# A change to a kernel

A Trainium2 kernel in raw Bass. Each change is traced through the code before it is run; then its result is given, and at the end why.

## The inputs

The reference program's inputs, by name, type and shape:

~~~text
x: float32 [32, 64, 256]
ctx_1024: float32 [32, 64, 128]
pos_1xS: int32 [1, 64]
mask_BxS_ik0: int32 [32, 64]
L0_xattn_ln_in_w: float32 [256]
L0_xattn_ln_post_attn_w: float32 [256]
L0_xattn_ln_post_cross_w: float32 [256]
L0_xattn_v_qkv: float32 [256, 768]
L0_xattn_l_qkv: float32 [256, 768]
L0_xattn_v_dense: float32 [256, 256]
L0_xattn_l_dense: float32 [256, 256]
L0_xattn_cq_w: float32 [256, 128]
L0_xattn_ckv_w: float32 [128, 256]
L0_xattn_cdense_w: float32 [128, 256]
L0_xattn_v_gate: float32 [256, 688]
L0_xattn_v_up: float32 [256, 688]
L0_xattn_v_down: float32 [688, 256]
L0_xattn_l_gate: float32 [256, 688]
L0_xattn_l_up: float32 [256, 688]
L0_xattn_l_down: float32 [688, 256]
L1_xattn_W_mem: float32 [256, 128]
L1_xattn_W_gate: float32 [256, 512]
L1_xattn_b_gate: float32 [256]
L1_xattn_norm_w: float32 [256]
~~~

## The kernel

This version passes the check below. Parts that the changes do not touch are left out, as marked.

~~~python
from contextlib import ExitStack
import numpy as np
import concourse.bass as bass
from concourse import mybir
F32 = mybir.dt.float32
F32R = mybir.dt.float32r
BF16 = mybir.dt.bfloat16
I32 = mybir.dt.int32
ALU = mybir.AluOpType
ACT = mybir.ActivationFunctionType
AX = mybir.AxisListType
P = 128
BATCH, SEQ, H = 32, 64, 256
NH, HD = 16, 16
CC, CHD = 128, 8
INTER = 688
N_TOK = BATCH * SEQ
TILES = 2
GT = TILES * P
GROUPS = N_TOK // GT
HC = H // P
NJ = 6
JW = -(-INTER // NJ)
JWS = [min(JW, INTER - j * JW) for j in range(NJ)]
PAIRS = NH // 2
EPS = 1e-6
NEG = -1.0e30
C_ID, C_ST, C_H16, C_H8, C_CAUS, C_BLK, C_ROPE, C_IOTA, C_END = np.cumsum(
    [0, P, SEQ, 4, 8, SEQ, P, 2 * HD, 1]).tolist()
# ... lines 30 to 45 left out
def xattn_kernel(nc, d, out):
    ctx = ExitStack()
    with ctx:
        def sb(name, shape, dt=F32):
            return ctx.enter_context(nc.sbuf_tensor(name, shape, dt))
        def sem(name):
# ... lines 52 to 58 stand in the diff
        w_cdense = sb("w_cdense", [P, H])
# ... lines 60 to 62 left out
        w_norm = sb("w_norm", [P, H])
        ln = sb("ln", [P, 3, HC])
        cst = sb("cst", [P, C_END])
        ident = cst[:, C_ID:C_ID + P]
# ... lines 67 to 74 stand in the diff
        route_t = sb("route_t", [P, 2, TILES * GROUPS])
        pow_eps = sb("pow_eps", [P, 2])
        x_sb = sb("x_sb", [P, TILES, H])
        xT = sb("xT", [P, HC, GT])
        xs = [[sb(f"xs_{e}{s}", [P, HC, GT], F32R) for s in ("hi", "lo")] for e in "vl"]
# ... lines 80 to 82 left out
        rstd = sb("rstd", [P, 4, TILES])
# ... lines 84 to 105 stand in the diff
        mp = [sb(f"mp{t}", [P, 2 * H]) for t in range(TILES)]
        mw = [sb(f"mw{t}", [P, P]) for t in range(TILES)]
# ... lines 108 to 115 stand in the diff
        Z = [ctx.enter_context(nc.psum_tensor(f"z_ps{t}", [P, 512], F32)) for t in range(TILES)]
        B = [ctx.enter_context(nc.psum_tensor(f"b_ps{t}", [P, 512], F32)) for t in range(TILES)]
# ... lines 118 to 129 stand in the diff
        def tl(n, t):
# ... lines 131 to 173 stand in the diff
            def load_xT(n):
# ... lines 175 to 185 left out
            def load_ctx_b(n):
                if not first(n):
                    sp.wait_ge(S["mem_ps"], tl(n, 1) - 2)
                sp.dma_start(ctxT_b[:, :], d["ctxT"][:, bass.ds(n * GT, GT)]).then_inc(S["ld_cb"], 16)
# ... lines 190 to 203 stand in the diff
            load_xT(1)
# ... lines 205 to 219 left out
        def _(act):
            for c in range(HC):
                act.dma_start(w_cq[:, c, :], d["L0_xattn_cq_w"][c * P:(c + 1) * P, :]).then_inc(S["ld_wa"], 16)
                for e, k in enumerate("vl"):
                    act.dma_start(w_dense[:, c, e, :], d[f"L0_xattn_{k}_dense"][c * P:(c + 1) * P, :]).then_inc(S["ld_wa"], 16)
            act.dma_start(w_ckv[:, :], d["L0_xattn_ckv_w"]).then_inc(S["ld_wa"], 16)
# ... lines 226 to 251 stand in the diff
                v = Y[t][:, 0:H].rearrange("p (a e k) -> p a e k", e=2, k=HD)
                for b in range(2):
                    rows = slice(b * SEQ, (b + 1) * SEQ)
                    for e in range(2):
                        act.activation(vb[t][e * SEQ:(e + 1) * SEQ, b, :, e, 0:HD], v[rows, :, e, :], ACT.Copy,
                                       scale=rstd[rows, 0, t:t + 1]).then_inc(S["vb_ready"], 1)
            def qkT(n, t):
                act.wait_ge(S["q_ps"], tl(n, t))
                act.activation(qT[t][:, :, :], Z[t][:, :].rearrange("p (g q) -> p g q", g=4), ACT.Copy).then_inc(S["qT_ready"], 1)
# ... lines 261 to 275 left out
            def cproj(n, t):
                act.wait_ge(S["ckv_ps"], tl(n, t))
                for b in range(2):
                    rows = slice(b * SEQ, (b + 1) * SEQ)
                    act.activation(qkz[t][rows, 2:4, b * SEQ:(b + 1) * SEQ],
                                   X[t][rows, 0:CC].rearrange("p (g c) -> p g c", g=2), ACT.Copy).then_inc(S["ck_ev"], 1)
                v = X[t][:, CC:2 * CC].rearrange("p (a e k) -> p a e k", e=2, k=CHD)
# ... lines 283 to 289 stand in the diff
            def cscore(n, t):
                act.wait_ge(S["csub"], tl(n, t))
                act.activation(E[t][:, :], E[t][:, :], ACT.Exp, scale=CHD ** -0.5).then_inc(S["cexp"], 1)
            def cprobT(n, t):
# ... lines 294 to 301 left out
            def miT(n, t):
                act.wait_ge(S["miT_ps"], n + 1)
                if not first(n):
                    act.wait_ge(S["gu_ps"], NJ * n)
                act.activation(ms[1][0][:, :, :], B[0][:, :].rearrange("p (c q) -> p c q", c=HC), ACT.Copy).then_inc(S["mh_ready"], 1)
# ... lines 307 to 314 stand in the diff
            def mem(n, t):
                act.wait_ge(S["mem_ps"], tl(n, t))
                act.activation(mp[t][:, :], B[t][:, :], ACT.Copy).then_inc(S["mem_ready"], 1)
            def mscore(n, t):
# ... lines 319 to 327 left out
            def gate(n, t):
                act.wait_ge(S["zb_ready"], tl(n, t))
                act.activation(z[t][:, :], z[t][:, :], ACT.Tanh, scale=0.5).then_inc(S["tz_ready"], 1)
                act.wait_ge(S["fused_ready"], tl(n, t))
# ... lines 332 to 338 stand in the diff
            dve.tensor_copy(ident_h[:, :], ident).then_inc(S["cst_ready"], 1)
# ... lines 340 to 346 stand in the diff
            dve.tensor_tensor(pos_f[:, 2, :], pos_f[:, 0, :], pos_f[:, 1, :], ALU.add).then_inc(S["pos_step"], 1)
            dve.wait_ge(S["pos_step"], 3)
            dve.tensor_scalar(pos_f[:, 0, :], pos_f[:, 2, :], 0.0, float(SEQ - 1), ALU.max, ALU.min).then_inc(S["pos_step"], 1)
# ... lines 350 to 355 left out
            dve.tensor_scalar(route_t[:, 1, :], Z[1][:, 0:TILES * GROUPS], -1.0, 1.0, ALU.mult, ALU.add).then_inc(S["route_t_ready"], 1)
            dve.wait_ge(S["ld_ln"], 16)
# ... lines 358 to 373 stand in the diff
                if not first(n):
# ... lines 375 to 379 left out
                def table(a, b):
                    return rope_r[:, t, a:b].unsqueeze(1).to_broadcast([P, 2 * NH, b - a])
# ... lines 382 to 395 stand in the diff
                dve.tensor_reduce(mx[:, t, :], s, AX.X, ALU.max).then_inc(max_ready, 1)
                dve.wait_ge(max_ready, tl(n, t))
                dve.tensor_tensor(E[t][:, :].rearrange("p (h k) -> p h k", k=SEQ), s,
                                  mx[:, t, :].unsqueeze(2).to_broadcast([P, NH, SEQ]), ALU.subtract).then_inc(sub_ready, 1)
            def score(n, t):
# ... lines 401 to 424 left out
            def cproj(n, t):
                dve.wait_ge(S["cq_ps"], tl(n, t))
                dve.wait_ge(S["r2"], tl(n, t))
                for b in range(2):
                    rows = slice(b * SEQ, (b + 1) * SEQ)
                    dve.tensor_scalar(qkz[t][rows, 0:2, b * SEQ:(b + 1) * SEQ],
                                      Y[t][rows, 0:CC].rearrange("p (g c) -> p g c", g=2),
# ... lines 432 to 438 stand in the diff
                dve.wait_ge(S["cpT_psy"], tl(n, t))
                dve.tensor_copy(pT[t][:, 4:8, :], Y[t].rearrange("p (a q) -> p a q", a=4)).then_inc(S["cpT_ready"], 1)
            def cpv(n, t):
                normed(t, n, CHD, S["cpv_ps"], S["crec"], S["catt_ready"])
            def cdense(n, t):
# ... lines 444 to 446 left out
                dve.tensor_tensor(h2[t][:, :], X[t][:, 0:H], h1[t][:, :], ALU.add).then_inc(S["h2_ready"], 1)
            def miT(n, t):
# ... lines 449 to 463 stand in the diff
                if not first(n):
                    dve.wait_ge(S["out_ready"], tl(n, t) - 2)
                routed_add(h3[t][:, :], B[t], h2[t][:, :], n, t, S["h3a"], S["h3_ready"])
            def mscore(n, t):
# ... lines 468 to 475 left out
            def gate(n, t):
                dve.wait_ge(S["gate_ps"], tl(n, t))
                if n is not None and t == 0:
                    dve.wait_ge(S["ld_rest"], 16 * 2)
                dve.tensor_tensor(z[t][:, :], B[t][:, 0:H], b_gate[:, :], ALU.add).then_inc(S["zb_ready"], 1)
                dve.wait_ge(S["tz_ready"], tl(n, t))
                dve.scalar_tensor_tensor(out=z[t][:, :], in0=z[t][:, :], scalar=1.0, in1=mc[t][:, 0:H],
                                         op0=ALU.add, op1=ALU.mult).then_inc(S["gm_ready"], 1)
                dve.wait_ge(S["gm_ready"], tl(n, t))
                dve.scalar_tensor_tensor(out=h3[t][:, :], in0=z[t][:, :], scalar=0.5, in1=h3[t][:, :],
                                         op0=ALU.mult, op1=ALU.add).then_inc(S["fused_ready"], 1)
# ... lines 487 to 504 stand in the diff
            pool.memset(pow_eps[:, 1:2], EPS).then_inc(S["small_ready"], 1)
            pool.memset(ones[:, :], 1.0).then_inc(S["small_ready"], 1)
# ... lines 507 to 549 stand in the diff
                for b in range(2):
                    rows = slice(b * SEQ, (b + 1) * SEQ)
                    pool.tensor_tensor(qkz[t][rows, :, b * SEQ:(b + 1) * SEQ],
# ... lines 553 to 558 stand in the diff
                inv_rms(2, t, n, S["ss2"], S["r3v"], S["r3"])
                pool.wait_ge(S["r3"], tl(n, t))
                if not first(n):
# ... lines 562 to 571 stand in the diff
                (sh, sl), (mh, ml) = stationary, moving
                pe.matmul(o, sh, mh, start=start, stop=False)
                pe.matmul(o, sh, ml, start=False, stop=False)
                return pe.matmul(o, sl, mh, start=False, stop=stop)
# ... lines 576 to 580 left out
            for i in range(TILES * GROUPS):
                last = pe.matmul(Z[1][:, i:i + 1], route[0:1, i * P:(i + 1) * P], ones[:, :], start=True, stop=True)
# ... lines 583 to 592 stand in the diff
# ... lines 593 to 597 left out
            def turn(n, t, groups, q_ps, k_ps):
                for g in range(groups):
# ... lines 600 to 606 stand in the diff
                pe.wait_ge(S["vb_ready"], 4 * tl(n, t))
                turn(n, t, 4, S["q_ps"], S["k_ps"])
            def score(n, t):
# ... lines 610 to 623 left out
# ... lines 624 to 640 stand in the diff
                    last = pe.transpose(Y[t][:, c * P:(c + 1) * P], att[t][:, c * P:(c + 1) * P], ident)
                last.then_inc(S["attT_ps"], 1)
            def dense(n, t):
# ... lines 644 to 663 left out
            def cqkT(n, t):
                pe.wait_ge(S["cq_ev"], 2 * tl(n, t))
                pe.wait_ge(S["ck_ev"], 2 * tl(n, t))
                turn(n, t, 2, S["cQ_ps"], S["cK_ps"])
# ... lines 668 to 674 left out
            def cprobT(n, t):
                pe.wait_ge(S["cexp"], tl(n, t))
                turn_probs(t, S["cpT_psx"], S["cpT_psy"])
# ... lines 678 to 684 stand in the diff
            def cdense(n, t):
                pe.wait_ge(S["cattT_ready"], tl(n, t))
                pe.matmul(X[t][:, 0:H], attT[t][:, 0, :], w_cdense[:, :], start=True, stop=True).then_inc(S["cdense_ps"], 1)
            def miT(n, t):
                if not first(n):
                    pe.wait_ge(S["out_ready"], 2 * n)
                for t in range(TILES):
                    pe.wait_ge(S["mi_ready"], tl(n, t))
                    for c in range(HC):
                        last = pe.transpose(B[0][:, c * GT + t * P:c * GT + (t + 1) * P], mi[t][:, c * P:(c + 1) * P], ident)
# ... lines 695 to 703 stand in the diff
                    for e in range(2):
                        for c in range(HC):
                            last = split_product(bank[0:w, g * GT:(g + 1) * GT],
                                                 [w_gu[s][:, g, e, c, j * JW:j * JW + w] for s in range(2)],
                                                 [ms[e][s][:, c, :] for s in range(2)],
                                                 start=(e == 0 and c == 0), stop=(e == 1 and c == HC - 1))
# ... lines 710 to 721 stand in the diff
                for c in range(HC):
                    last = pe.transpose(B[t][:, c * P:(c + 1) * P], h3[t][:, c * P:(c + 1) * P], ident)
# ... lines 724 to 729 stand in the diff
# ... lines 730 to 732 left out
            def mscore(n, t):
# ... lines 734 to 764 left out
        types=a["mask_BxS_ik0"].reshape(1, N_TOK), pos=a["pos_1xS"],
        W_memT=a["L1_xattn_W_mem"].T, W_gateT=a["L1_xattn_W_gate"].T, b_gate=a["L1_xattn_b_gate"], w_norm=a["L1_xattn_norm_w"],
        ln=np.stack(norms).reshape(3 * HC, P).T, consts=shape_constants(),
# ... lines 768 to 778 left out
~~~

## The check

Each version is built for the chip and then run in the instruction-level simulator with its race detector on. The run must end, and the outputs must be finite and agree with the reference within bounds. A version can fail by a data race, a semaphore race, a deadlock, NaN or inf, wrong values, a read of memory that it has not written, or a refusal by the build. The simulator fills memory that was never written with NaN and refuses most reads of bytes that still belong to an earlier tile. The race detector takes semaphore waits and drains, with what follows from them, as order. Queue order serves between TensorE's matmuls and transposes, except in the row-tile case below; on another engine it does not order a compute instruction's write after an earlier compute instruction's read, whatever the distance. It also counts as data races, when nothing orders them, two engines on one PSUM bank and 32-partition quadrant, reads included; two matmuls from different row tiles of one tiling mode into one bank and quadrant; and two Pool instructions in which different Q7 cores both read or both write the same 16 partitions, the cores being counted from each operand's start partition. A wait on an engine's compute instruction covers its earlier compute instructions. Most reads of SBUF or PSUM bytes last written under another tensor's name are refused, padding included.

## Change 1, to the kernel above

~~~diff
--- before.py
+++ after.py
@@ -52,7 +52,7 @@
             return ctx.enter_context(nc.semaphore(name))
         w_qkv = [sb(f"w_qkv_{s}", [P, 2, HC, 3 * H], F32R) for s in ("hi", "lo")]
         w_gu = [sb(f"w_gu_{s}", [P, 2, 2, HC, INTER], F32R) for s in ("hi", "lo")]
-        w_down = sb("w_down", [JW, NJ, 2, H])
+        w_down = [sb(f"w_down_{s}", [JW, NJ, 2, H], F32R) for s in ("hi", "lo")]
         w_dense = sb("w_dense", [P, HC, 2, H])
         w_cq = sb("w_cq", [P, HC, CC])
         w_ckv = sb("w_ckv", [P, 2 * CC])
@@ -67,8 +67,6 @@
         ident_h = sb("ident_h", [P, P], BF16)
         causal_h = sb("causal_h", [P, 8, SEQ], BF16)
         block_h = sb("block_h", [P, P], BF16)
-        pos_i = sb("pos_i", [SEQ, P], I32)
-        pos_f = sb("pos_f", [SEQ, 3, P])
         rope = sb("rope", [P, 2 * HD])
         route = sb("route", [P, N_TOK], BF16)
         ones = sb("ones", [1, 1], BF16)
@@ -84,22 +82,21 @@
         rope_r = sb("rope_r", [P, TILES, 2 * HD])
         qkz = [sb(f"qkz{t}", [P, 8, P]) for t in range(TILES)]
         qT = [sb(f"qT{t}", [P, 4, P]) for t in range(TILES)]
+        kc = [sb(f"kc{t}", [P, 4 * SEQ]) for t in range(TILES)]
         kT = [sb(f"kT{t}", [P, 16 * SEQ]) for t in range(TILES)]
         E = [sb(f"E{t}", [P, NH * SEQ]) for t in range(TILES)]
-        pT = [sb(f"pT{t}", [P, PAIRS, P]) for t in range(TILES)]
+        pT = [kT[t][:, :].rearrange("p (a q) -> p a q", a=PAIRS) for t in range(TILES)]
         vb = [sb(f"vb{t}", [P, 2, PAIRS, 2, HD + 1]) for t in range(TILES)]
-        cvb = [sb(f"cvb{t}", [P, 2, PAIRS, 2, CHD + 1]) for t in range(TILES)]
         mx = sb("mx", [P, TILES, NH])
         rec = sb("rec", [P, TILES, NH])
         att = [sb(f"att{t}", [P, H]) for t in range(TILES)]
         attT = [sb(f"attT{t}", [P, HC, P]) for t in range(TILES)]
         h1 = [sb(f"h1_{t}", [P, H]) for t in range(TILES)]
-        h1T = [sb(f"h1T{t}", [P, HC, P]) for t in range(TILES)]
+        h1T = attT
         h2 = [sb(f"h2_{t}", [P, H]) for t in range(TILES)]
-        mi = [sb(f"mi{t}", [P, H]) for t in range(TILES)]
         ms = [[sb(f"ms_{e}{s}", [P, HC, GT], F32R) for s in ("hi", "lo")] for e in "vl"]
         th = [sb(f"th{k}", [P, GT]) for k in range(2)]
-        hid = sb("hid", [P, NJ, GT])
+        hid = [sb(f"hid_{s}", [P, NJ, GT], F32R) for s in ("hi", "lo")]
         h3 = [sb(f"h3_{t}", [P, H]) for t in range(TILES)]
         h3T = [sb(f"h3T{t}", [P, HC, P]) for t in range(TILES)]
         ctxT_b = sb("ctxT_b", [P, GT])
@@ -108,8 +105,10 @@
         mwT = [sb(f"mwT{t}", [P, P]) for t in range(TILES)]
         mm = sb("mm", [P, TILES, 4])
         mc = [sb(f"mc{t}", [P, 2 * H]) for t in range(TILES)]
+        mi = [mc[t][:, 0:H] for t in range(TILES)]
         z = [sb(f"z{t}", [P, H]) for t in range(TILES)]
-        res = [sb(f"res{t}", [P, H]) for t in range(TILES)]
+        pos_i = h3[0][0:SEQ, 0:P].bitcast(I32)
+        pos_f = mp[0][0:SEQ, 0:3 * P].rearrange("p (a s) -> p a s", a=3)
         xy = [ctx.enter_context(nc.psum_tensor(f"xy{t}", [P, 2, 512], F32)) for t in range(TILES)]
         X = [xy[t][:, 0, :] for t in range(TILES)]
         Y = [xy[t][:, 1, :] for t in range(TILES)]
@@ -118,12 +117,12 @@
         names = """ld_cst ld_pos ld_types ld_ln ld_bias ld_wa ld_wb ld_x ld_xT ld_ca ld_cb ld_rest
             cst_ready pos_step hot_ready rope_ps rope_ready zeroed type_step route_ready route_ps route_t_ready small_ready
             wsplit_hi wsplit_lo cq_ready
-            xh_ready xl_ready xv_ready xs_ready ssx r1v r1 roper
-            qk_ps v_ps rope_a rope_b qkz_ready vb_ready q_ps k_ps qT_ready kT_ready s_ps max_ready sub_ready exp_ready
+            xh_ready xl_ready xv_hi xv_lo xs_hi xs_lo ssx r1v r1 roper
+            qk_ps v_ps rope_a rope_b qkz_ready vb_ready q_ps k_ps qT_ready kc_ready kT_ready s_ps max_ready sub_ready exp_ready
             pT_psx pT_psy pT_readyx pT_ready pv_ps rec_ready att_ready attT_ps attT_ready dense_ps h1a h1_ready ss1 r2v r2
-            h1T_ps h1T_ready cq_ps ckv_ps cq_ev ck_ev cvb_ready cQ_ps cK_ps cqT_ready ckT_ready cs_ps cmax csub cexp
+            h1T_ps h1T_ready cq_ps ckv_ps cq_ev ck_ev cvb_ready cQ_ps cK_ps cqT_ready ckc_ready ckT_ready cs_ps cmax csub cexp
             cpT_psx cpT_psy cpT_readyx cpT_ready cpv_ps crec catt_ready cattT_ps cattT_ready cdense_ps h2_ready ss2 r3v r3 mi_ready
-            miT_ps mh_ready ml_ready mv_ready ms_ready gu_ps th_ready gt_ready hid_ready down_ps h3a h3_ready h3T_ps h3T_ready
+            miT_ps mh_ready ml_ready mv_hi mv_lo ms_hi ms_lo gu_ps th_ready gt_ready hid_ready hid_hi hid_lo down_ps h3a h3_ready h3T_ps h3T_ready
             mem_ps mem_ready ms_ps mmax mmaxs mexp mrec mw_ready mwT_ps mwT_ready mc_ps mc_ready gate_ps zb_ready tz_ready gm_ready
             fused_ready ss4 r4v r4 out_ready""".split()
         S = {n: sem(n) for n in names}
@@ -131,43 +130,64 @@
             return 2 * n + t + 1
         def first(n):
             return isinstance(n, int) and n == 0
-        stage = [E[0][:, :], E[1][:, :], pT[0][:].rearrange("p a b -> p (a b)"), pT[1][:].rearrange("p a b -> p (a b)")]
+        stage = [E[0][:, :], E[1][:, :], kT[0][:, :], kT[1][:, :]]
         split = []
         for e, k in enumerate("vl"):
             for c in range(HC):
-                split.append((d[f"L0_xattn_{k}_qkv"][c * P:(c + 1) * P, :], (0, c), w_qkv[0][:, e, c, :], w_qkv[1][:, e, c, :], 3 * H))
+                split.append((d[f"L0_xattn_{k}_qkv"][c * P:(c + 1) * P, :], (0, c), w_qkv[0][:, e, c, :], w_qkv[1][:, e, c, :], P, 3 * H))
         for g, nm in enumerate(("gate", "up")):
             for e, k in enumerate("vl"):
                 for c in range(HC):
-                    split.append((d[f"L0_xattn_{k}_{nm}"][c * P:(c + 1) * P, :], (2, c), w_gu[0][:, g, e, c, :], w_gu[1][:, g, e, c, :], INTER))
+                    split.append((d[f"L0_xattn_{k}_{nm}"][c * P:(c + 1) * P, :], (2, c), w_gu[0][:, g, e, c, :], w_gu[1][:, g, e, c, :], P, INTER))
+        N_QKV = 2 * HC
+        for e, k in enumerate("vl"):
+            for j in range(0, NJ, 3):
+                if j + 3 < NJ:
+                    split.append((d[f"L0_xattn_{k}_down"][j * JW:(j + 3) * JW, :].rearrange("(j p) n -> p j n", p=JW), None,
+                                  w_down[0][:, j:j + 3, e, :], w_down[1][:, j:j + 3, e, :], JW, 3 * H))
+                else:
+                    split.append((d[f"L0_xattn_{k}_down"][j * JW:(j + 2) * JW, :].rearrange("(j p) n -> p j n", p=JW), None,
+                                  w_down[0][:, j:j + 2, e, :], w_down[1][:, j:j + 2, e, :], JW, 2 * H))
+                    split.append((d[f"L0_xattn_{k}_down"][(j + 2) * JW:INTER, :], None,
+                                  w_down[0][0:JWS[-1], j + 2, e, :], w_down[1][0:JWS[-1], j + 2, e, :], JWS[-1], H))
         NSTAGE = len(stage)
+        def staged(k):
+            _, _, hi, _, rows, cols = split[k]
+            raw = stage[k % NSTAGE][0:rows, 0:cols]
+            return raw if len(hi.shape) == 2 else raw.rearrange("p (j n) -> p j n", n=H)
         stored = [sem(f"stored{t}") for t in range(TILES)]
         wload = [sem(f"wload{k}") for k in range(NSTAGE)]
-        def order(a, b):
-            A, Bs = a is not None, b is not None
-            def both(name):
-                return [(name, a, 0), (name, a, 1)] if A else []
-            def bt(name, *tiles):
-                return [(name, b, t) for t in tiles] if Bs else []
-            steps = []
-            steps += [("xsplit", a, 0)] if A else []
-            steps += bt("miT", 0) + bt("mlp", 0) + bt("mlp", 1)
-            steps += both("qkv") + bt("mlp", 2) + both("rope") + both("qkT") + bt("mlp", 3) + both("score") + bt("mlp", 4)
-            steps += both("probT") + bt("mlp", 5) + both("pv") + bt("down", 0) + both("ctxT") + bt("down", 1) + both("dense")
-            steps += bt("h3T", 0, 1) + both("h1T") + bt("mem", 0, 1) + both("cproj") + bt("mscore", 0, 1) + both("cqkT")
-            steps += bt("attnT", 0, 1) + both("cscore") + bt("mc", 0, 1) + both("cprobT") + bt("gate", 0, 1)
-            steps += both("cpv") + both("cctxT") + both("cdense")
-            return steps
+        def order(a, b, more):
+            def A(*steps):
+                return [(name, a, t) for name, t in steps] if a is not None else []
+            def B(*steps):
+                return [(name, b, t) for name, t in steps] if b is not None else []
+            def mlp(*js):
+                return B(*[x for j in js for x in (("mlp", j), ("hid", j))])
+            def nxt(*steps):
+                return [(name, a + 1, t) for name, t in steps] if more else []
+            return (A(("qkv", 0)) + B(("miT", 0)) + A(("rope", 0), ("qkv", 1), ("rope", 1)) + mlp(0, 1) + A(("qkT", 0), ("qkT", 1))
+                    + mlp(2) + A(("score", 0)) + mlp(3) + A(("score", 1)) + mlp(4) + A(("probT", 0)) + mlp(5) + A(("probT", 1), ("pv", 0))
+                    + B(("down", 0)) + A(("pv", 1), ("ctxT", 0), ("ctxT", 1)) + B(("down", 1)) + A(("dense", 0), ("dense", 1))
+                    + B(("h3T", 0), ("h3T", 1)) + A(("h1T", 0), ("h1T", 1)) + B(("mem", 0), ("mem", 1)) + A(("cproj", 0), ("cproj", 1))
+                    + nxt(("xsplit", 0))
+                    + B(("mscore", 0), ("mscore", 1)) + A(("cqkT", 0), ("cqkT", 1)) + B(("attnT", 0), ("attnT", 1)) + A(("cscore", 0))
+                    + B(("mc", 0)) + A(("cscore", 1)) + B(("mc", 1)) + A(("cprobT", 0)) + B(("gate", 0)) + A(("cprobT", 1), ("cpv", 0))
+                    + B(("gate", 1)) + A(("cpv", 1), ("cctxT", 0), ("cctxT", 1), ("cdense", 0), ("cdense", 1)) + nxt(("xsq", 0), ("xsq", 1)))
         def run(eng, steps):
-            def one(a, b):
-                for name, n, t in order(a, b):
+            def one(a, b, more=True):
+                for name, n, t in order(a, b, more):
                     if name in steps:
                         steps[name](n, t)
+            for name, t in (("xsplit", 0), ("xsq", 0), ("xsq", 1)):
+                if name in steps:
+                    steps[name](0, t)
             one(0, None)
             one(1, 0)
-            with eng.Fori(2, GROUPS) as n:
+            with eng.Fori(2, GROUPS - 1) as n:
                 one(n, n - 1)
-            one(None, GROUPS - 1)
+            one(GROUPS - 1, GROUPS - 2, more=False)
+            one(None, GROUPS - 1, more=False)
         block = ctx.enter_context(nc.Block())
         @block.sync
         def _(sp):
@@ -190,14 +210,14 @@
             def store(n):
                 for t in range(TILES):
                     sp.wait_ge(S["out_ready"], tl(n, t))
-                    sp.dma_start(out[bass.ds(n * GT + t * P, P), :], res[t][:, :]).then_inc(stored[t], 16)
+                    sp.dma_start(out[bass.ds(n * GT + t * P, P), :], z[t][:, :]).then_inc(stored[t], 16)
             sp.dma_start(cst[:, :], d["consts"]).then_inc(S["ld_cst"], 16)
             sp.dma_start(ln[:, :, :].rearrange("p i c -> p (i c)"), d["ln"]).then_inc(S["ld_ln"], 16)
             load_xT(0)
-            for k, (src, _, _, _, cols) in enumerate(split):
+            for k, (src, _, _, _, rows, cols) in enumerate(split):
                 if k >= NSTAGE:
                     sp.wait_ge(S["wsplit_lo"], k - NSTAGE + 1)
-                sp.dma_start(stage[k % NSTAGE][:, 0:cols], src).then_inc(wload[k % NSTAGE], 16)
+                sp.dma_start(staged(k), src).then_inc(wload[k % NSTAGE], 16)
                 if k == 3:
                     load_x(0)
                     load_ctx_a(0)
@@ -226,26 +246,22 @@
             act.dma_start(w_cdense[:, :], d["L0_xattn_cdense_w"]).then_inc(S["ld_wa"], 16)
             act.dma_start(w_mem[:, :], d["W_memT"]).then_inc(S["ld_wb"], 16)
             act.dma_start(w_gate[:, :, :], d["W_gateT"].rearrange("(c p) n -> p c n", p=P)).then_inc(S["ld_wb"], 16)
-            for e, k in enumerate("vl"):
-                act.dma_start(w_down[:, 0:NJ - 1, e, :],
-                              d[f"L0_xattn_{k}_down"][0:(NJ - 1) * JW, :].rearrange("(j p) n -> p j n", p=JW)).then_inc(S["ld_wb"], 16)
-                act.dma_start(w_down[0:JWS[-1], NJ - 1, e, :], d[f"L0_xattn_{k}_down"][(NJ - 1) * JW:INTER, :]).then_inc(S["ld_wb"], 16)
             act.wait_ge(S["ld_ln"], 16)
-            for k, (_, (i, c), hi, _, cols) in enumerate(split):
+            for k, (_, norm, hi, _, _, _) in enumerate(split):
                 act.wait_ge(wload[k % NSTAGE], 16 * (k // NSTAGE + 1))
-                act.activation(hi, stage[k % NSTAGE][:, 0:cols], ACT.Copy, scale=ln[:, i, c:c + 1]).then_inc(S["wsplit_hi"], 1)
+                act.activation(hi, staged(k), ACT.Copy, scale=ln[:, norm[0], norm[1]:norm[1] + 1] if norm else 1.0).then_inc(S["wsplit_hi"], 1)
             def square_sum(src, scratch, k, t, done):
                 act.activation(scratch, src, ACT.Square, scale=H ** -0.5, accum_out=ss[:, k, t:t + 1]).then_inc(done, 1)
             def xsplit(n, t):
                 act.wait_ge(S["ld_xT"], 16 * n + 16)
                 if not first(n):
-                    act.wait_ge(S["v_ps"], tl(n, 1) - 2)
+                    act.wait_ge(S["v_ps"], 2 * n)
                 act.activation(xs[1][0][:, :, :], xT[:, :, :], ACT.Copy).then_inc(S["xh_ready"], 1)
+            def xsq(n, t):
                 act.wait_ge(S["ld_x"], 16 * n + 16)
-                for t in range(TILES):
-                    if not first(n):
-                        act.wait_ge(S["ss2"], tl(n, t) - 2)
-                    square_sum(x_sb[:, t, :], att[t][:, :], 0, t, S["ssx"])
+                if not first(n):
+                    act.wait_ge(S["h2_ready"], tl(n, t) - 2)
+                square_sum(x_sb[:, t, :], h1[t][:, :], 0, t, S["ssx"])
             def rope_v(n, t):
                 act.wait_ge(S["v_ps"], tl(n, t))
                 act.wait_ge(S["r1"], tl(n, t))
@@ -283,7 +299,7 @@
                 for b in range(2):
                     rows = slice(b * SEQ, (b + 1) * SEQ)
                     for e in range(2):
-                        act.activation(cvb[t][e * SEQ:(e + 1) * SEQ, b, :, e, 0:CHD], v[rows, :, e, :], ACT.Copy).then_inc(S["cvb_ready"], 1)
+                        act.activation(vb[t][e * SEQ:(e + 1) * SEQ, b, :, e, HD - CHD:HD], v[rows, :, e, :], ACT.Copy).then_inc(S["cvb_ready"], 1)
             def cqkT(n, t):
                 act.wait_ge(S["cQ_ps"], tl(n, t))
                 act.activation(qT[t][:, 0:2, :], Z[t][:, 0:2 * P].rearrange("p (g q) -> p g q", g=2), ACT.Copy).then_inc(S["cqT_ready"], 1)
@@ -307,8 +323,15 @@
             def mlp(n, j):
                 act.wait_ge(S["gu_ps"], NJ * n + j + 1)
                 if j >= 2:
-                    act.wait_ge(S["gt_ready"], NJ * n + j - 1)
+                    act.wait_ge(S["hid_lo"], NJ * n + j - 1)
+                elif not first(n):
+                    act.wait_ge(S["hid_lo"], NJ * n)
                 act.activation(th[j % 2][0:JWS[j], :], B[(j + 1) % 2][0:JWS[j], 0:GT], ACT.Tanh, scale=0.5).then_inc(S["th_ready"], 1)
+            def hid_hi(n, j):
+                act.wait_ge(S["hid_ready"], NJ * n + j + 1)
+                if not first(n):
+                    act.wait_ge(S["down_ps"], 2 * n)
+                act.activation(hid[0][0:JWS[j], j, :], th[j % 2][0:JWS[j], :], ACT.Copy).then_inc(S["hid_hi"], 1)
             def h3T_(n, t):
                 act.wait_ge(S["h3T_ps"], tl(n, t))
                 act.activation(h3T[t][:, :, :], B[t][:, 0:H].rearrange("p (c q) -> p c q", c=HC), ACT.Copy).then_inc(S["h3T_ready"], 1)
@@ -332,7 +355,7 @@
                 square_sum(h3[t][:, :], z[t][:, :], 3, t, S["ss4"])
             run(act, dict(xsplit=xsplit, rope=rope_v, qkT=qkT, score=score, probT=probT, ctxT=ctxT, dense=dense, h1T=h1T_,
                           cproj=cproj, cqkT=cqkT, cscore=cscore, cprobT=cprobT, cctxT=cctxT, cdense=cdense, miT=miT, mlp=mlp,
-                          h3T=h3T_, mem=mem, mscore=mscore, attnT=attnT, mc=mc_, gate=gate))
+                          hid=hid_hi, h3T=h3T_, mem=mem, mscore=mscore, attnT=attnT, mc=mc_, gate=gate, xsq=xsq))
         @block.vector
         def _(dve):
             dve.wait_ge(S["ld_cst"], 16)
@@ -340,7 +363,7 @@
             dve.tensor_copy(causal_h[:, :, :], cst[:, C_CAUS:C_CAUS + SEQ].unsqueeze(1).to_broadcast([P, 8, SEQ])).then_inc(S["cst_ready"], 1)
             dve.tensor_copy(block_h[:, :], cst[:, C_BLK:C_BLK + P]).then_inc(S["cst_ready"], 1)
             dve.wait_ge(S["ld_pos"], 32)
-            dve.tensor_copy(pos_f[:, 0, :], pos_i[:, :]).then_inc(S["pos_step"], 1)
+            dve.tensor_copy(pos_f[:, 0, :], pos_i).then_inc(S["pos_step"], 1)
             dve.wait_ge(S["pos_step"], 1)
             dve.tensor_scalar(pos_f[:, 1, :], pos_f[:, 0, :], 0.0, float(SEQ), ALU.is_lt, ALU.mult).then_inc(S["pos_step"], 1)
             dve.wait_ge(S["pos_step"], 2)
@@ -358,16 +381,29 @@
             dve.wait_ge(S["ld_wa"], 16 * 8)
             for c in range(HC):
                 dve.tensor_scalar(w_cq[:, c, :], w_cq[:, c, :], ln[:, 1, c:c + 1], None, ALU.mult).then_inc(S["cq_ready"], 1)
-            for k, (_, (i, c), hi, lo, cols) in enumerate(split):
+            for k, (_, norm, hi, lo, _, _) in enumerate(split):
                 dve.wait_ge(S["wsplit_hi"], k + 1)
-                dve.scalar_tensor_tensor(out=lo, in0=stage[k % NSTAGE][:, 0:cols], scalar=ln[:, i, c:c + 1], in1=hi.bitcast(F32),
-                                         op0=ALU.mult, op1=ALU.subtract).then_inc(S["wsplit_lo"], 1)
+                if norm:
+                    dve.scalar_tensor_tensor(out=lo, in0=staged(k), scalar=ln[:, norm[0], norm[1]:norm[1] + 1], in1=hi.bitcast(F32),
+                                             op0=ALU.mult, op1=ALU.subtract).then_inc(S["wsplit_lo"], 1)
+                else:
+                    dve.tensor_tensor(lo, staged(k), hi.bitcast(F32), ALU.subtract).then_inc(S["wsplit_lo"], 1)
+            def route_hi(n, s, v_ready, ready):
+                m = route[:, bass.ds(n * GT, GT)].unsqueeze(1).to_broadcast([P, HC, GT])
+                dve.tensor_tensor(s[0][0][:, :, :], s[1][0][:, :, :].bitcast(F32), m, ALU.mult).then_inc(v_ready, 1)
+                dve.wait_ge(v_ready, n + 1)
+                dve.tensor_tensor(s[1][0][:, :, :], s[1][0][:, :, :].bitcast(F32), s[0][0][:, :, :].bitcast(F32),
+                                  ALU.subtract).then_inc(ready, 1)
             def xsplit(n, t):
+                if first(n):
+                    dve.wait_ge(S["route_ready"], 3)
                 dve.wait_ge(S["xh_ready"], n + 1)
                 dve.tensor_tensor(xs[1][1][:, :, :], xT[:, :, :], xs[1][0][:, :, :].bitcast(F32), ALU.subtract).then_inc(S["xl_ready"], 1)
-                for t in range(TILES):
-                    dve.wait_ge(S["r1"], tl(n, t))
-                    dve.tensor_scalar(rope_r[:, t, :], rope[:, :], rstd[:, 0, t:t + 1], None, ALU.mult).then_inc(S["roper"], 1)
+                dve.wait_ge(S["xl_ready"], n + 1)
+                route_hi(n, xs, S["xv_hi"], S["xs_hi"])
+            def xsq(n, t):
+                dve.wait_ge(S["r1"], tl(n, t))
+                dve.tensor_scalar(rope_r[:, t, :], rope[:, :], rstd[:, 0, t:t + 1], None, ALU.mult).then_inc(S["roper"], 1)
             def rope_q(n, t):
                 dve.wait_ge(S["qk_ps"], tl(n, t))
                 dve.wait_ge(S["roper"], tl(n, t))
@@ -382,14 +418,12 @@
                 dve.tensor_tensor(straight, qk, table(0, HD), ALU.mult).then_inc(S["rope_a"], 1)
                 dve.tensor_tensor(turned[:, :, 0:hd2], qk[:, :, hd2:HD], table(HD, HD + hd2), ALU.mult).then_inc(S["rope_b"], 1)
                 dve.tensor_tensor(turned[:, :, hd2:HD], qk[:, :, 0:hd2], table(HD + hd2, 2 * HD), ALU.mult).then_inc(S["rope_b"], 1)
-            def expand(t, groups, heads, mask, done):
-                k = Y[t][:, 0:groups * SEQ].rearrange("p (g k) -> p g k", g=groups)
-                dve.tensor_tensor(kT[t][:, :].rearrange("p (g h k) -> p g h k", g=groups, h=heads),
-                                  k.unsqueeze(2).to_broadcast([P, groups, heads, SEQ]),
-                                  mask.unsqueeze(1).unsqueeze(3).to_broadcast([P, groups, heads, SEQ]), ALU.mult).then_inc(done, 1)
+            def compact(t, groups, done):
+                dve.tensor_reduce(kc[t][:, 0:groups * SEQ].rearrange("p (g k) -> p g k", g=groups),
+                                  Y[t][:, 0:groups * P].rearrange("p (g b k) -> p g k b", g=groups, b=2), AX.X, ALU.add).then_inc(done, 1)
             def qkT(n, t):
                 dve.wait_ge(S["k_ps"], tl(n, t))
-                expand(t, 4, 4, cst[:, C_H16:C_H16 + 4], S["kT_ready"])
+                compact(t, 4, S["kc_ready"])
             def max_sub(t, n, s_ps, max_ready, sub_ready):
                 s = xy[t][:, :, :].rearrange("p b (h k) -> p (b h) k", k=SEQ)
                 dve.wait_ge(s_ps, tl(n, t))
@@ -432,7 +466,7 @@
                                       rstd[rows, 1, t:t + 1], None, ALU.mult).then_inc(S["cq_ev"], 1)
             def cqkT(n, t):
                 dve.wait_ge(S["cK_ps"], tl(n, t))
-                expand(t, 2, 8, cst[:, C_H8:C_H8 + 8], S["ckT_ready"])
+                compact(t, 2, S["ckc_ready"])
             def cscore(n, t):
                 max_sub(t, n, S["cs_ps"], S["cmax"], S["csub"])
             def cprobT(n, t):
@@ -449,15 +483,15 @@
                 dve.wait_ge(S["mh_ready"], n + 1)
                 dve.tensor_tensor(ms[1][1][:, :, :], B[0][:, :].rearrange("p (c q) -> p c q", c=HC),
                                   ms[1][0][:, :, :].bitcast(F32), ALU.subtract).then_inc(S["ml_ready"], 1)
+                dve.wait_ge(S["ml_ready"], n + 1)
+                route_hi(n, ms, S["mv_hi"], S["ms_hi"])
             def mlp(n, j):
                 w, g, u = JWS[j], B[(j + 1) % 2][0:JWS[j], 0:GT], B[(j + 1) % 2][0:JWS[j], GT:2 * GT]
                 dve.wait_ge(S["th_ready"], NJ * n + j + 1)
-                if not first(n):
-                    dve.wait_ge(S["down_ps"], tl(n, 1) - 2)
-                dve.scalar_tensor_tensor(out=hid[0:w, j, :], in0=th[j % 2][0:w, :], scalar=1.0, in1=g,
+                dve.scalar_tensor_tensor(out=th[j % 2][0:w, :], in0=th[j % 2][0:w, :], scalar=1.0, in1=g,
                                          op0=ALU.add, op1=ALU.mult).then_inc(S["gt_ready"], 1)
                 dve.wait_ge(S["gt_ready"], NJ * n + j + 1)
-                dve.scalar_tensor_tensor(out=hid[0:w, j, :], in0=hid[0:w, j, :], scalar=0.5, in1=u,
+                dve.scalar_tensor_tensor(out=th[j % 2][0:w, :], in0=th[j % 2][0:w, :], scalar=0.5, in1=u,
                                          op0=ALU.mult, op1=ALU.mult).then_inc(S["hid_ready"], 1)
             def down(n, t):
                 dve.wait_ge(S["down_ps"], tl(n, t))
@@ -487,18 +521,19 @@
                 dve.wait_ge(S["r4"], tl(n, t))
                 if not first(n):
                     dve.wait_ge(stored[t], 16 * n)
-                dve.scalar_tensor_tensor(out=res[t][:, :], in0=h3[t][:, :], scalar=rstd[:, 3, t:t + 1], in1=w_norm[:, :],
+                dve.scalar_tensor_tensor(out=z[t][:, :], in0=h3[t][:, :], scalar=rstd[:, 3, t:t + 1], in1=w_norm[:, :],
                                          op0=ALU.mult, op1=ALU.mult).then_inc(S["out_ready"], 1)
             run(dve, dict(xsplit=xsplit, rope=rope_q, qkT=qkT, score=score, probT=probT, pv=pv, dense=dense, cproj=cproj,
                           cqkT=cqkT, cscore=cscore, cprobT=cprobT, cpv=cpv, cdense=cdense, miT=miT, mlp=mlp, down=down,
-                          mscore=mscore, gate=gate))
+                          mscore=mscore, gate=gate, xsq=xsq))
         @block.gpsimd
         def _(pool):
             pool.dma_start(pos_i[:, 0:SEQ], d["pos"][0, :].partition_broadcast(SEQ)).then_inc(S["ld_pos"], 16)
             pool.dma_start(pos_i[:, SEQ:P], d["pos"][0, :].partition_broadcast(SEQ)).then_inc(S["ld_pos"], 16)
             half_tok = N_TOK // 2
+            types_raw = [qkz[k][:, :, :].rearrange("p a b -> p (a b)") for k in range(2)]
             for k in range(2):
-                pool.dma_start(kT[k][:, :].bitcast(I32), d["types"][0, k * half_tok:(k + 1) * half_tok].partition_broadcast(P)).then_inc(S["ld_types"], 16)
+                pool.dma_start(types_raw[k].bitcast(I32), d["types"][0, k * half_tok:(k + 1) * half_tok].partition_broadcast(P)).then_inc(S["ld_types"], 16)
             pool.dma_start(b_gate[:, :], d["b_gate"].partition_broadcast(P)).then_inc(S["ld_rest"], 16)
             pool.dma_start(w_norm[:, :], d["w_norm"].partition_broadcast(P)).then_inc(S["ld_rest"], 16)
             pool.memset(pow_eps[:, 0:1], -0.5).then_inc(S["small_ready"], 1)
@@ -507,43 +542,42 @@
             pool.memset(route[:, SEQ - 1:N_TOK:SEQ], 0.0).then_inc(S["route_ready"], 1)
             pool.wait_ge(S["ld_types"], 32)
             for k in range(2):
-                pool.tensor_scalar(kT[k][:, :], kT[k][:, :].bitcast(I32), 1.0, None, ALU.is_equal).then_inc(S["type_step"], 1)
+                pool.tensor_scalar(types_raw[k], types_raw[k].bitcast(I32), 1.0, None, ALU.is_equal).then_inc(S["type_step"], 1)
             pool.wait_ge(S["type_step"], 2)
             for k in range(2):
-                hot = kT[k][:, :].rearrange("p (b s) -> p b s", s=SEQ)
+                hot = types_raw[k].rearrange("p (b s) -> p b s", s=SEQ)
                 pool.tensor_tensor(route[:, k * half_tok:(k + 1) * half_tok].rearrange("p (b s) -> p b s", s=SEQ)[:, :, 0:SEQ - 1],
                                    hot[:, :, 0:SEQ - 1], hot[:, :, 1:SEQ], ALU.mult).then_inc(S["route_ready"], 1)
             pool.wait_ge(S["small_ready"], 3)
+            pool.wait_ge(S["route_ready"], 3)
             for t in range(TILES):
                 pool.memset(qkz[t][:, :, :], 0.0).then_inc(S["zeroed"], 1)
                 pool.memset(vb[t][:, :, :, :, :], 0.0).then_inc(S["zeroed"], 1)
-                pool.memset(cvb[t][:, :, :, :, :], 0.0).then_inc(S["zeroed"], 1)
-            pool.wait_ge(S["zeroed"], 3 * TILES)
+            pool.wait_ge(S["zeroed"], 2 * TILES)
             for t in range(TILES):
                 for e in range(2):
                     rows = slice(e * SEQ, (e + 1) * SEQ)
                     pool.memset(vb[t][rows, :, :, e, HD:HD + 1], 1.0).then_inc(S["zeroed"], 1)
-                    pool.memset(cvb[t][rows, :, :, e, CHD:CHD + 1], 1.0).then_inc(S["zeroed"], 1)
-                    pool.wait_ge(S["zeroed"], 3 * TILES + 4 * t + 2 * e + 2)
+                    pool.wait_ge(S["zeroed"], 2 * TILES + 2 * t + e + 1)
             def inv_rms(k, t, n, sums, mid, done):
                 pool.wait_ge(sums, tl(n, t))
                 pool.tensor_tensor(var[:, k, t:t + 1], ss[:, k, t:t + 1], pow_eps[:, 1:2], ALU.add).then_inc(mid, 1)
                 pool.wait_ge(mid, tl(n, t))
                 pool.tensor_tensor(rstd[:, k, t:t + 1], var[:, k, t:t + 1], pow_eps[:, 0:1], ALU.pow).then_inc(done, 1)
-            def parts(n, s, hi_ready, lo_ready, mv, ready):
+            def route_lo(n, s, lo_ready, v_ready, ready):
                 m = route[:, bass.ds(n * GT, GT)].unsqueeze(1).to_broadcast([P, HC, GT])
-                for k in range(2):
-                    pool.wait_ge(S["route_ready"], 3)
-                    pool.wait_ge((hi_ready, lo_ready)[k], n + 1)
-                    pool.tensor_tensor(s[0][k][:, :, :], s[1][k][:, :, :].bitcast(F32), m, ALU.mult).then_inc(mv, 1)
-                for k in range(2):
-                    pool.wait_ge(mv, 2 * n + k + 1)
-                    pool.tensor_tensor(s[1][k][:, :, :], s[1][k][:, :, :].bitcast(F32), s[0][k][:, :, :].bitcast(F32),
-                                       ALU.subtract).then_inc(ready, 1)
+                pool.wait_ge(S["route_ready"], 3)
+                pool.wait_ge(lo_ready, n + 1)
+                pool.tensor_tensor(s[0][1][:, :, :], s[1][1][:, :, :].bitcast(F32), m, ALU.mult).then_inc(v_ready, 1)
+                pool.wait_ge(v_ready, n + 1)
+                pool.tensor_tensor(s[1][1][:, :, :], s[1][1][:, :, :].bitcast(F32), s[0][1][:, :, :].bitcast(F32),
+                                   ALU.subtract).then_inc(ready, 1)
             def xsplit(n, t):
-                for t in range(TILES):
-                    inv_rms(0, t, n, S["ssx"], S["r1v"], S["r1"])
-                parts(n, xs, S["xh_ready"], S["xl_ready"], S["xv_ready"], S["xs_ready"])
+                route_lo(n, xs, S["xl_ready"], S["xv_lo"], S["xs_lo"])
+            def xsq(n, t):
+                if not first(n):
+                    pool.wait_ge(S["vb_ready"], 4 * (tl(n, t) - 2))
+                inv_rms(0, t, n, S["ssx"], S["r1v"], S["r1"])
             def rope_add(n, t):
                 pool.wait_ge(S["rope_a"], tl(n, t))
                 pool.wait_ge(S["rope_b"], 4 * n + 2 * t + 2)
@@ -553,6 +587,18 @@
                                        E[t][rows, 0:2 * H].rearrange("p (g c) -> p g c", g=8),
                                        E[t][rows, 2 * H:4 * H].rearrange("p (g c) -> p g c", g=8), ALU.add).then_inc(S["qkz_ready"], 1)
                     pool.wait_ge(S["qkz_ready"], 4 * n + 2 * t + b + 1)
+            def expand(t, groups, heads, mask, done):
+                pool.tensor_tensor(kT[t][:, :].rearrange("p (g h k) -> p g h k", g=groups, h=heads),
+                                   kc[t][:, 0:groups * SEQ].rearrange("p (g k) -> p g k", g=groups).unsqueeze(2).to_broadcast([P, groups, heads, SEQ]),
+                                   mask.unsqueeze(1).unsqueeze(3).to_broadcast([P, groups, heads, SEQ]), ALU.mult).then_inc(done, 1)
+            def qkT(n, t):
+                pool.wait_ge(S["kc_ready"], tl(n, t))
+                if not first(n):
+                    pool.wait_ge(S["cpv_ps"], tl(n, t) - 2)
+                expand(t, 4, 4, cst[:, C_H16:C_H16 + 4], S["kT_ready"])
+            def cqkT(n, t):
+                pool.wait_ge(S["ckc_ready"], tl(n, t))
+                expand(t, 2, 8, cst[:, C_H8:C_H8 + 8], S["ckT_ready"])
             def dense(n, t):
                 inv_rms(1, t, n, S["ss1"], S["r2v"], S["r2"])
             def cdense(n, t):
@@ -562,10 +608,14 @@
                     pool.wait_ge(S["miT_ps"], n)
                 pool.tensor_tensor(mi[t][:, :], h2[t][:, :], rstd[:, 2, t:t + 1].to_broadcast([P, H]), ALU.mult).then_inc(S["mi_ready"], 1)
             def miT(n, t):
-                parts(n, ms, S["mh_ready"], S["ml_ready"], S["mv_ready"], S["ms_ready"])
+                route_lo(n, ms, S["ml_ready"], S["mv_lo"], S["ms_lo"])
+            def hid_lo(n, j):
+                pool.wait_ge(S["hid_hi"], NJ * n + j + 1)
+                pool.tensor_tensor(hid[1][0:JWS[j], j, :], th[j % 2][0:JWS[j], :], hid[0][0:JWS[j], j, :].bitcast(F32),
+                                   ALU.subtract).then_inc(S["hid_lo"], 1)
             def gate(n, t):
                 inv_rms(3, t, n, S["ss4"], S["r4v"], S["r4"])
-            run(pool, dict(xsplit=xsplit, rope=rope_add, dense=dense, cdense=cdense, miT=miT, gate=gate))
+            run(pool, dict(xsplit=xsplit, xsq=xsq, rope=rope_add, qkT=qkT, cqkT=cqkT, dense=dense, cdense=cdense, miT=miT, hid=hid_lo, gate=gate))
         @block.tensor
         def _(pe):
             def split_product(o, stationary, moving, start, stop):
@@ -583,10 +633,11 @@
             last.then_inc(S["route_ps"], 1)
             def qkv(n, t):
                 cols = slice(t * P, (t + 1) * P)
-                pe.wait_ge(S["xs_ready"], 2 * n + 2)
+                pe.wait_ge(S["xs_hi"], n + 1)
+                pe.wait_ge(S["xs_lo"], n + 1)
                 if first(n):
                     pe.wait_ge(S["wsplit_lo"], 4)
-                    pe.wait_ge(S["zeroed"], 7 * TILES)
+                    pe.wait_ge(S["zeroed"], 4 * TILES)
                 else:
                     pe.wait_ge(S["h2_ready"], tl(n, t) - 2)
                 for o, a, b, done in ((X[t], 0, 2 * H, S["qk_ps"]), (Y[t][:, 0:H], 2 * H, 3 * H, S["v_ps"])):
@@ -600,7 +651,7 @@
                     last = pe.transpose(Z[t][:, g * P:(g + 1) * P], qkz[t][:, g, :], ident)
                 last.then_inc(q_ps, 1)
                 for g in range(groups):
-                    last = pe.matmul(Y[t][:, g * SEQ:(g + 1) * SEQ], qkz[t][:, groups + g, :], cst[:, C_ST:C_ST + SEQ], start=True, stop=True)
+                    last = pe.transpose(Y[t][:, g * P:(g + 1) * P], qkz[t][:, groups + g, :], ident)
                 last.then_inc(k_ps, 1)
             def qkT(n, t):
                 pe.wait_ge(S["qkz_ready"], 4 * n + 2 * t + 2)
@@ -624,17 +675,17 @@
             def probT(n, t):
                 pe.wait_ge(S["exp_ready"], tl(n, t))
                 turn_probs(t, S["pT_psx"], S["pT_psy"])
-            def apply(t, v, hd, done):
+            def apply(t, hd, done):
                 for b in range(2):
                     for a in range(PAIRS):
                         last = pe.matmul(Z[t][b * SEQ:(b + 1) * SEQ, a * 2 * (hd + 1):(a + 1) * 2 * (hd + 1)],
-                                         pT[t][:, a, b * SEQ:(b + 1) * SEQ], v[t][:, b, a, :, :].rearrange("p e k -> p (e k)"),
+                                         pT[t][:, a, b * SEQ:(b + 1) * SEQ], vb[t][:, b, a, :, HD - hd:HD + 1],
                                          start=True, stop=True)
                 last.then_inc(done, 1)
             def pv(n, t):
                 pe.wait_ge(S["pT_readyx"], tl(n, t))
                 pe.wait_ge(S["pT_ready"], tl(n, t))
-                apply(t, vb, HD, S["pv_ps"])
+                apply(t, HD, S["pv_ps"])
             def ctxT(n, t):
                 pe.wait_ge(S["att_ready"], tl(n, t))
                 for c in range(HC):
@@ -678,7 +729,7 @@
             def cpv(n, t):
                 pe.wait_ge(S["cpT_readyx"], tl(n, t))
                 pe.wait_ge(S["cpT_ready"], tl(n, t))
-                apply(t, cvb, CHD, S["cpv_ps"])
+                apply(t, CHD, S["cpv_ps"])
             def cctxT(n, t):
                 pe.wait_ge(S["catt_ready"], tl(n, t))
                 pe.transpose(Y[t][:, 0:CC], att[t][:, 0:CC], ident).then_inc(S["cattT_ps"], 1)
@@ -695,9 +746,10 @@
                 last.then_inc(S["miT_ps"], 1)
             def mlp(n, j):
                 w, bank = JWS[j], B[(j + 1) % 2]
-                pe.wait_ge(S["ms_ready"], 2 * n + 2)
+                pe.wait_ge(S["ms_hi"], n + 1)
+                pe.wait_ge(S["ms_lo"], n + 1)
                 if first(n) and j == 0:
-                    pe.wait_ge(S["wsplit_lo"], len(split))
+                    pe.wait_ge(S["wsplit_lo"], N_QKV + 4 * HC)
                 if j >= 2:
                     pe.wait_ge(S["hid_ready"], NJ * n + j - 1)
                 for g in range(2):
@@ -710,12 +762,13 @@
                 last.then_inc(S["gu_ps"], 1)
             def down(n, t):
                 if t == 0:
-                    pe.wait_ge(S["hid_ready"], NJ * n + NJ)
-                if first(n):
-                    pe.wait_ge(S["ld_wb"], 16 * 6)
+                    pe.wait_ge(S["hid_lo"], NJ * n + NJ)
+                if first(n) and t == 0:
+                    pe.wait_ge(S["wsplit_lo"], len(split))
                 for j in range(NJ):
-                    last = pe.matmul(B[t][:, :], hid[0:JWS[j], j, t * P:(t + 1) * P], w_down[0:JWS[j], j, :, :].rearrange("p e n -> p (e n)"),
-                                     start=(j == 0), stop=(j == NJ - 1))
+                    last = split_product(B[t][:, :], [hid[s][0:JWS[j], j, t * P:(t + 1) * P] for s in range(2)],
+                                         [w_down[s][0:JWS[j], j, :, :].rearrange("p e n -> p (e n)") for s in range(2)],
+                                         start=(j == 0), stop=(j == NJ - 1))
                 last.then_inc(S["down_ps"], 1)
             def h3T_(n, t):
                 pe.wait_ge(S["h3_ready"], tl(n, t))
@@ -724,6 +777,8 @@
                 last.then_inc(S["h3T_ps"], 1)
             def mem(n, t):
                 pe.wait_ge(S["ld_cb"], 16 * n + 16)
+                if first(n) and t == 0:
+                    pe.wait_ge(S["ld_wb"], 16 * 2)
                 pe.wait_ge(S["h3T_ready"], tl(n, t))
                 tok = ctxT_b[:, t * P:(t + 1) * P]
                 pe.matmul(B[t][:, 0:H], tok, w_mem[:, :], start=True, stop=True)
~~~

### Trace

1. Hunks in order.
 - Weights: `w_down` becomes an F32R hi/lo pair.
 - Tensors: `pos_i`/`pos_f` become views of `h3[0]`/`mp[0]`; `kc` is new; `pT` views `kT`; `cvb` folds into `vb`; `h1T` is `attT`; `mi` views `mc`; `hid` is a pair; `res` goes.
 - Semaphores: xv/xs/mv/ms split into hi/lo; `kc_ready`, `ckc_ready`, `hid_hi`, `hid_lo` are new.
 - `split` gains the down weights; `order` and `run` move `xsplit` and a new `xsq` into the preceding group's trip.
 - SP: `store` reads `z[t]`; loads use `staged(k)`.
 - ACT: `w_down` loads go; `xsq` uses `h1` as scratch; `hid_hi` is new.
 - DVE: `route_hi` and `compact` are new; mlp works in `th`; the final write goes to `z`.
 - Pool: types live in `qkz`; `expand`, `route_lo` and `hid_lo` are new.
 - PE: K is transposed; `apply` slices `vb`; down is a split product.

2. Does the staging index properly? JW = 115 and the last JWS is 113. `split` holds 4 + 8 + 2·3 = 18 entries. For j=0 the test 3<6 takes three blocks; for j=3 it fails, giving two blocks and a 113-row one. The widest is 768 columns of 1024. PE mlp waits `N_QKV + 4 * HC` = 12 and down waits 18. Each reload of a stage waits `wsplit_lo` ≥ k-3, and DVE's lo step itself waits for ACT's hi step. The counts agree.

3. Can DVE's first rope write to `E` meet its last staging read (k=16, 17)? Queue order would not suffice on DVE. DVE waits on its own `xl_ready` ≥ 1 in `xsplit(0)`, which covers earlier DVE instructions, so this is ordered. Pool's first `expand` into `kT` waits `kc_ready`, a later DVE increment, so it is covered too.

4. Who clears the types out of `qkz`? Pool waits `route_ready` ≥ 3 (one memset and two products) before the memsets. `zeroed` reaches 4 from those memsets and then rises by one for each of four ones-memsets, to 8 = `4 * TILES`, as PE expects.

5. Is K still the same? Row block b of `qkz` fills only columns b·64 onward, so a transpose leaves zeros in the other 64 tokens. Reducing over b in `"p g k b"` gives what the stacked-identity matmul gave. `Y[t]` takes 4·128 = 512 fp32, one bank. PE waits `vb_ready` before writing there, after ACT's read of Y. The values hold.

6. Does `pT` overwrite `kT` too early? Probabilities follow PE transposes that come after the scores. Group n's `expand` waits `cpv_ps` at tl(n,t)-2, the last reader in group n-1. The context `expand` descends from `cK_ps`, after `pv` on PE. These reuses are ordered.

7. For shared `vb`, the context half is columns 8:16 and the one stays in column 16. `HD - hd:HD + 1` takes 9 or 17 columns. ACT's second write waits `ckv_ps`, behind PE's `pv`; the next main write waits `v_ps`, behind `cpv`. Closed.

8. For `mi` in `mc`: Pool's write in `cdense(n)` follows `r3`, hence `ss2`, which squares h2 after DVE's cdense, itself after DVE's gate of group n-1 read `mc`. PE's `miT` then precedes the next `mc` write through `mc_ps`. `h1T = attT` is likewise separated by PE's dense.

9. Hidden trips: ACT tanh at j≥2 waits `hid_lo` for j-2, so `th[j%2]` is free; at j=0, 1 it waits 6n. `hid[0]` waits `down_ps` 2n, and `hid_lo` follows `hid_hi`. For n=1, PE down waits `hid_lo` 12. No reuse is open.

10. Can the moved `xsplit(n+1)` hang? It waits `v_ps` ≥ 2(n+1), met by both qkv tiles earlier in that trip. The loop covers n = 2..6, the peeled trip is 7, and the largest next group is 7. SP's load order after `load_xT(1)` is left out, so its placement cannot be checked. `xsq` on `h1` waits the preceding `h2_ready`; Pool's rewrite of `rstd` waits the preceding four `vb_ready` increments per tile.

11. Who guards `z[t]` now that the store reads it? SP runs `sp.dma_start(out[...], z[t][:, :]).then_inc(stored[t], 16)` after `out_ready`. In DVE's gate, `stored[t]` ≥ 16n is waited only before the last write. The same step writes `z` far earlier: `dve.tensor_tensor(z[t][:, :], B[t][:, 0:H], b_gate[:, :], ALU.add)`. That write waits only on `gate_ps` (and the first group's `ld_rest`).

12. By hand, tile 0. Gate(0): zb, tanh and gm use z; ACT squares h3 with z as scratch; DVE writes the result; `out_ready` rises; SP starts store 0, whose completion brings `stored[0]` to 16. Gate(1): DVE passes `gate_ps` ≥ 3 and writes z[0]. Up to here DVE has made no wait on `stored[0]`; the wait for 16 comes after `r4` in this same step. In a middle trip, gate(4) writes z having waited only for 48, which covers stores 0 to 2, with store 3 unwaited. Gate(7) stands likewise to store 6.

13. Could another chain imply completion? `down` waits `out_ready`, which says the result was written, not that the DMA has read it. PE's `miT` waits `out_ready` as well. SP's later loads follow the store in issue; the DMA page of the Trainium skill says completion is not FIFO per issuing engine and that the completion semaphore is the order an author has. The printed `store` has no wait on `stored`. DVE lines 468 to 475 are left out, but they are unchanged, and in the old code `stored` protected `res` alone. ACT's tanh on z also follows the unguarded write.

14. The rest: down weights are F32R on both sides, and `mem` waits `ld_wb` 32 for the two remaining loads. Space adds 20480 bytes per partition and removes 18688, net 1792; the total cannot be formed.

15. Forecast: the store's read of `z[t]` and the next group's gate write are unordered on every schedule from group 1 on. The write-after-read race should be reported even if the DMA would usually finish first. The unseen SP load order is a weaker, merely possible fault. A data race is expected.

Verdict before the run: it fails with a data race (chance of passing: 6 in 100).

### Result

The version failed with a data race.

~~~text
RaceCondition: Single-core race (core 0)
WRITE(z0) without proper synchronization with prior op READ(z0) that updates stored0 to 96, but this WRITE only waited on stored0 >= 80. The prior op is SDMA packets on HWDGE queue of SP (qSPDynamicHW) engines 0,1,2,3,4,5,6,7,8,9,10,11,12,13,14,15 (#61 on engine 0).
Prior Instruction I-140 :  SP DMACopy out=[dt.float32@out_0_dram_set:R[SP_tmp_138][[256, 128], [1, 256]], R64[SP_bcreg1_lo:SP_bcreg1_hi]] in=[dt.float32@z0_set:[[256, 128], [1, 256]], R64[SP_bcreg1_lo:SP_bcreg1_hi]] queue=qSPDynamicHW mode=Copy oob_is_err=True cce_op=AluOpType.bypass single_packet=False ant_dge_precooked=True  update:S[stored0]+=16
Current Instruction I-1554 : DVE TensorTensor wait:S[ld_rest]>=32 out=[dt.float32@z0_set:[[256, 128], [1, 256]]] in=[dt.float32@b_ps0_set:[[512, 128], [1, 256]], dt.float32@b_gate_set:[[256, 128], [1, 256]]] op=AluOpType.add  update:S[zb_ready]++1
~~~

## Trying a fix

Step 12 found this: I-1554 is the gate add into `z0`, covered only by `stored0 >= 80`, while store 5's read ends at 96, so this is gate(6). The repair must put the 16n wait ahead of the add; the step's later writes follow it.

~~~diff
--- before.py
+++ after.py
@@ -512,4 +512,6 @@
                 if n is not None and t == 0:
                     dve.wait_ge(S["ld_rest"], 16 * 2)
+                if not first(n):
+                    dve.wait_ge(stored[t], 16 * n)
                 dve.tensor_tensor(z[t][:, :], B[t][:, 0:H], b_gate[:, :], ALU.add).then_inc(S["zb_ready"], 1)
                 dve.wait_ge(S["tz_ready"], tl(n, t))
@@ -520,6 +522,4 @@
                                          op0=ALU.mult, op1=ALU.add).then_inc(S["fused_ready"], 1)
                 dve.wait_ge(S["r4"], tl(n, t))
-                if not first(n):
-                    dve.wait_ge(stored[t], 16 * n)
                 dve.scalar_tensor_tensor(out=z[t][:, :], in0=h3[t][:, :], scalar=rstd[:, 3, t:t + 1], in1=w_norm[:, :],
                                          op0=ALU.mult, op1=ALU.mult).then_inc(S["out_ready"], 1)
~~~

Waiting for 16n before the add completes stores 0 to n-1 of that tile; ACT's tanh and square scratch and the final DVE write follow through `zb_ready`, `fused_ready` and `r4`. The count is unchanged and space is untouched. Store n-1 needs only the preceding `out_ready`, so a deadlock would need an unprinted SP wait on the current gate. A second race hidden by the first is the larger remaining risk, but the other reuses appear ordered. Chance of passing: 83 in 100.

The patched version passed the check.

The pass confirms that the moved wait cures the race; the patched version was not run on a chip. It adds no order beyond the need: the add is the first write to `z` in the step. It gives up the overlap of the preceding store with gate from that add to the `r4` wait. The pass also shows no deadlock from the unprinted SP lines, which the forecast left open. No other printed place needs mending.

## Why change 1 failed

In the earlier passing kernel the store read `res[t]`, and the wait on `stored[t]` before gate's last write protected that buffer. `z` needed no such wait.

The rule is in the Trainium skill's DMA page: the order an author has against a DMA is its full completion semaphore. A chip would have the same hazard and could store wrong bytes; whether its timing ever does so is not run.

The trace in hindsight. The forecast was right. Steps 11 to 13 decided it: the store reads `z`, the first gate write carries no wait on `stored`, and for gate(6) no other chain shows completion.

Step 11 is false in "the first group's `ld_rest`". The condition is `if n is not None and t == 0`, so tile 0 waits on it in every group, and I-1554 shows that wait. It orders nothing against the store.

Step 12's arithmetic for gate(4), 48 with store 3 unwaited, has the form of the message's 80 against 96. The message names a single pair and does not show that gate(1) raced, as step 15 expects.

Step 13's remark on SP's later loads rests on left-out lines, as does step 10's open doubt on load order. The patched version's pass settles that doubt for this check.

To carry over. When a store is redirected from its own buffer to a scratch tile, find the first write to that tile in the next trip, by any engine, and check that the wait on the store's full completion count comes before it, not just before the final write.
